# A change to a kernel

A Trainium2 kernel in raw Bass. Each change is traced through the code before it is run; then its result is given, and at the end why.

## The inputs

The reference program's inputs, by name, type and shape:

~~~text
x: float32 [8, 128, 256]
ctx_1024: float32 [8, 128, 128]
fside_BxSx2_0: float32 [8, 128, 2]
mask_BxS2_bf1: bool [8, 128]
g_xattn: float32 [4]
g_ffn: float32 [4]
L0_xattn_Wq: float32 [256, 2048]
L0_xattn_Wk: float32 [128, 2048]
L0_xattn_Wv: float32 [128, 2048]
L0_xattn_Wo: float32 [2048, 256]
L0_xattn_gq: float32 [128]
L0_xattn_gk: float32 [128]
L0_ffn_gate_W_packed: int32 [2048, 128]
L0_ffn_gate_scales: float32 [2048, 8]
L0_ffn_up_W_packed: int32 [2048, 128]
L0_ffn_up_scales: float32 [2048, 8]
L0_ffn_down_W_packed: int32 [256, 1024]
L0_ffn_down_scales: float32 [256, 64]
L1_xattn_Wq: float32 [256, 256]
L1_xattn_bq: float32 [256]
L1_xattn_Wk: float32 [128, 256]
L1_xattn_bk: float32 [256]
L1_xattn_Wv: float32 [128, 256]
L1_xattn_bv: float32 [256]
L1_xattn_Wkv_dca: float32 [128, 512]
L1_xattn_bkv_dca: float32 [512]
L1_xattn_qn_w: float32 [16]
L1_xattn_qn_b: float32 [16]
L1_xattn_kn_w: float32 [16]
L1_xattn_kn_b: float32 [16]
L1_xattn_kn_dca_w: float32 [16]
L1_xattn_kn_dca_b: float32 [16]
L1_xattn_Wo: float32 [256, 256]
L1_xattn_bo: float32 [256]
L1_ffn_input2: float32 [256, 256]
L1_ffn_scale: float32 []
L1_ffn_scale1: float32 []
L2_xattn_Wq: float32 [256, 2048]
L2_xattn_Wk: float32 [128, 1024]
L2_xattn_Wv: float32 [128, 1024]
L2_xattn_Wo: float32 [2048, 256]
L2_ffn_wq_gate: int32 [704, 256]
L2_ffn_s_gate: float32 [704]
L2_ffn_wq_up: int32 [704, 256]
L2_ffn_s_up: float32 [704]
L2_ffn_wq_down: int32 [256, 704]
L2_ffn_s_down: float32 [256]
L3_xattn_Wq: float32 [256, 256]
L3_xattn_Wkv: float32 [128, 512]
L3_xattn_Wout: float32 [256, 256]
L3_xattn_bout: float32 [256]
L3_ffn_gate_w: float32 [16, 256]
L3_ffn_w1: float32 [16, 256, 176]
L3_ffn_w2: float32 [16, 176, 256]
L3_ffn_sw1: float32 [1, 256, 176]
L3_ffn_sw2: float32 [1, 176, 256]
~~~

## The kernel

This version passes the check below. Parts that the changes do not touch are left out, as marked.

~~~python
from contextlib import ExitStack
import concourse.bass as bass
from concourse import mybir
F32 = mybir.dt.float32
BF16 = mybir.dt.bfloat16
I32 = mybir.dt.int32
U32 = mybir.dt.uint32
U8 = mybir.dt.uint8
ALU = mybir.AluOpType
ACT = mybir.ActivationFunctionType
AX = mybir.AxisListType.X
P = 128
B = 8
CB = 4
CT = CB * P
# ... lines 16 to 19 left out
HEADS = 16
MOE_H = 176
EXPERTS = 16
MOE_ALL = (EXPERTS + 1) * MOE_H
HID2 = 704
NEG = 1e30
RSQRT_SEED = float(0x5F3759DF)
def tile_sizes(total):
    return [min(P, total - i) for i in range(0, total, P)]
TILES = {1: tile_sizes(2048), 5: tile_sizes(HID2), 7: tile_sizes(MOE_ALL)}
FFN_BASE = {n: sum(len(TILES[m // 2]) for m in range(n) if m // 2 in TILES) for n in range(STAGES)}
DOWN_BASE = {n: FFN_BASE[n] - sum(m // 2 in TILES for m in range(n)) for n in range(STAGES)}
TURN_LAG, OUT_LAG = 4, 5
class Narrow:
    def __init__(self, s):
        self.s = s
        self.hd = 16 if s == 2 else 8
        self.heads = P // self.hd
        self.keys = 112 if s == 2 else 128
        self.scale = float(self.hd) ** -0.5
        self.groups = self.heads // 4
# ... lines 41 to 47 stand in the diff
        self.turn_steps = {mid: (1, 0), mid + 2: (1, 1), late: (2, 0), late + 2: (2, 1)}
    def turned_copy(self, gi):
        if gi < 5 * B:
            return "scalar", gi + 1
        gi -= 5 * B
        return ("scalar", 5 * B + gi // 2 + 1) if gi % 2 else ("vector", gi // 2 + 1)
    def spread(self, t, f):
        if self.s == 2:
            return "gpsimd", 2 * t + f + 1
        return ("gpsimd", 2 * B + t + 1) if f else ("vector", t + 1)
    def steps(self):
        for t in range(B):
            for k, (f, g) in enumerate(self.order):
                yield t, f, g, k, self.group_base + t * self.n + k
GATE_LEAD = {1: 0, 5: 0, 7: 8}
DOWN_LAG = 2
def build(nc, dram, out):
    with ExitStack() as ctx:
        def sb(name, shape, dt=F32):
            return ctx.enter_context(nc.sbuf_tensor(name, shape, dt))
        sems = {}
# ... lines 69 to 71 left out
        bank = [ctx.enter_context(nc.psum_tensor(f"bank{i}", [P, 512], F32)) for i in range(8)]
# ... lines 73 to 81 left out
        xT = sb("xT", [P, 2, 2, CT])
# ... lines 83 to 109 left out
        A = sb("A", [P, 10240])
        Bw = sb("Bw", [P, 12288])
        H = sb("H", [P, 8192])
        S = sb("S", [P, 5120])
        R = sb("R", [P, 4608])
        X = sb("X", [P, 1024])
# ... lines 116 to 132 left out
        mask_bias = R[:, 0:1024]
# ... lines 134 to 143 left out
        down_scale = R[:, 1024:1280]
        fp4_slot = [(R[:, 1024 * i:1024 * i + 512].bitcast(U32), R[:, 1024 * i + 512:1024 * i + 1024]) for i in range(3)]
        fp4_tmp = ring(R, 3072, 2)
        nq = {2: split(A[:, 0:512], "p (k n) -> p k n", k=2), 6: split(Bw[:, 4352:4864], "p (k n) -> p k n", k=2)}
# ... lines 148 to 160 left out
        q_bias, kv_bias = R[:, 0:256], R[:, 256:768]
        dca_bias = R[:, 768:1280]
        ln_w, ln_b = R[:, 1280:1312], R[:, 1312:1344]
        dca_lnw, dca_lnb = R[:, 1344:1360], R[:, 1360:1376]
        out_bias = {2: R[:, 1376:1632], 6: R[:, 1280:1536]}
        q_tok, q_tmp, dca_diff = S[:, 0:256], S[:, 512:768], S[:, 1024:1280]
        np_ring, npt_ring = ring(S, 2048, 6), ring(R, 3072, 2)
        nqT = ring(X, 0, 2, 256)
        n_out = X[:, 512:768]
        kbd = [H[:, 2048 * f:2048 * (f + 1)] for f in range(2)]
        vpad = [H[:, 4096 + 2048 * f:4096 + 2048 * (f + 1)] for f in range(2)]
        sel = R[:, 1536:1536 + MOE_ALL // 2].bitcast(BF16)
        comb_tok = split(R[:, 3072:3584], "p (b e) -> p b e", b=CB)
        combT = R[:, 3584:3840].bitcast(BF16)
# ... lines 175 to 179 left out
        v_chain, tg_ready = sem("v_chain"), sem("tg_ready")
# ... lines 181 to 184 left out
        ln_done, xT_mm, xT_cp = sem("ln_done"), sem("xT_mm"), sem("xT_cp")
        y_ready, resid_done, stored = sem("y_ready"), sem("resid_done"), sem("stored")
# ... lines 187 to 195 left out
        (n_q, n_tok, n_tr, n_qT, n_kbd_v, n_kbd_g, n_vpad, n_s, n_nb, n_ex, n_rs, n_pn, n_ptm, n_ptc_v, n_ptc_a,
         n_otm, n_otc, vpad_zero) = (
            sem("n_q"), sem("n_tok"), sem("n_tr"), sem("n_qT"), sem("n_kbd_v"), sem("n_kbd_g"), sem("n_vpad"),
# ... lines 199 to 204 left out
        NAR = {s: Narrow(s) for s in (2, 6)}
# ... lines 206 to 215 left out
        def _(sp):
# ... lines 217 to 234 left out
            for p in range(12):
# ... lines 236 to 240 left out
                load(scale,
                     dram[f"ff0_{name}_s"][:, cols].unsqueeze(1).broadcast_to([8, 16, 512]), f"fp4_{p % 3}")
            sp.wait_ge(fp4_done, 24)
            for dst, name in ((q_bias, "bq"), (kv_bias, "bkv"), (dca_bias, "bkv_dca"), (ln_w[:, 0:16], "qn_w"),
                              (ln_w[:, 16:32], "kn_w"), (ln_b[:, 0:16], "qn_b"), (ln_b[:, 16:32], "kn_b"),
# ... lines 246 to 282 left out
        def _(pe):
# ... lines 284 to 316 left out
            def wide(n):
# ... lines 318 to 335 left out
                pe.wait_ge(xT_cp, 2 * n + 2)
                for i in range(HEADS + 4):
                    if i < HEADS:
                        if i:
                            pe.wait_ge(q_sq if s == 0 else q_cp, base + i)
                        for f in range(2):
                            w = L0_wq[:, f, i * P:(i + 1) * P] if s == 0 else L2_m[:, f, i, :]
                            mm = nc.tensor.matmul(bank[0][:, :], w, xT[:, c, f, :], start=(f == 0), stop=(f == 1))
# ... lines 344 to 409 left out
            def context(n, i):
                s, c = n // 2 + 1, n % 2
                na = NAR[s]
# ... lines 413 to 416 left out
                bt = na.batch_base + CB * c + j
                if j:
                    pe.wait_ge(c_tok, bt)
                    if bt >= 2:
                        pe.wait_ge(c_kT, bt - 1)
# ... lines 422 to 426 left out
                if j < CB:
                    if bt == na.batch_base:
                        pe.wait_ge(ld["L1"] if s == 2 else ld["ff2"], 80 if s == 2 else 128)
                    if bt:
                        pe.wait_ge(c_v, bt)
                    if c and j == 0:
                        pe.wait_ge(xT_cp, 2 * n + 2)
                    nc.tensor.matmul(bank[4][:, :], ctxT[:, CB * c + j, :], nkv[s], start=True, stop=True)\
                        .then_inc(c_kv, 1)
            def dca(n, i):
                if n == 2 and i in DCA_V_STEPS:
                    b = DCA_V_STEPS.index(i)
                    if b == 0:
                        pe.wait_ge(ld["L1"], 80)
                        pe.wait_ge(dca_copied, 2)
                    else:
                        pe.wait_ge(dca_ready, b)
                    if b >= 2:
                        pe.wait_ge(c_kT, b // 2)
                    nc.tensor.matmul(bank[5][:, 0:256], dca_ctx8[:, b, :], dca_w[:, 256:512],
                                     start=True, stop=True).then_inc(dca_mm, 1)
                if n == 3 and i == 0:
                    pe.wait_ge(xT_cp, 8)
                    nc.tensor.matmul(bank[5][:, 0:256], dca_ctx, dca_w[:, 0:256], start=True, stop=True)\
                        .then_inc(dca_mm, 1)
                if n == 3 and i == 4:
                    pe.wait_ge(dca_norm, 1)
# ... lines 454 to 459 stand in the diff
                if s == 1:
                    pe.wait_ge(fp4_done, 24)
                elif s == 5:
                    pe.wait_ge(ff2_cast, 3)
                else:
                    pe.wait_ge(ld["moe1"], 16)
                    pe.wait_ge(ld["ff2"], 128)
                pe.wait_ge(xT_cp, 2 * n + 2)
                if s == 7:
                    for b in range(CB):
                        for f in range(2):
                            mm = nc.tensor.matmul(bank[2][:, b * 16:(b + 1) * 16], xT[:, c, f, b * P:(b + 1) * P],
                                                  router_w[:, f, :], start=(f == 0), stop=(f == 1))
                    mm.then_inc(r_mm, 1)
                size = len(tiles)
                for i in range(size + lead + DOWN_LAG):
                    if i < size:
                        w = tiles[i]
                        if i >= 2:
                            pe.wait_ge(g_act, base + i - 1)
                        for f in range(2):
                            mm = nc.tensor.matmul(bank[i % 2][0:w, :], ff_gate[s][:, f, i * P:i * P + w],
                                                  xT[:, c, f, :], start=(f == 0), stop=(f == 1))
                        mm.then_inc(g_mm, 1)
                    m = i - lead
                    if 0 <= m < size:
# ... lines 486 to 489 left out
                                mm = nc.tensor.transpose(bank[3][:, b * P:(b + 1) * P], comb_tok[:, b, :], ident)
                            mm.then_inc(r_tr, 1)
                            pe.wait_ge(r_combT, n - 13)
                        if m >= 2:
                            pe.wait_ge(h_done, base + m - 1)
                        if s == 7:
                            mm = nc.tensor.matmul(bank[2 + m % 2][0:w, :], sel[:, m * P:m * P + w], combT[:, :],
                                                  start=True, stop=True)
                        else:
                            for f in range(2):
                                mm = nc.tensor.matmul(bank[2 + m % 2][0:w, :], ff_up[s][:, f, m * P:m * P + w],
                                                      xT[:, c, f, :], start=(f == 0), stop=(f == 1))
                        mm.then_inc(u_mm, 1)
                    if s in (1, 5):
                        if s == 1:
                            dca(n, i)
                        context(n, i)
                    if m == size and n + 1 < STAGES:
                        if s in (1, 5):
                            pe.wait_ge(c_v, NAR[s + 1].batch_base + CB * c + CB)
                            pe.wait_ge(c_kT, NAR[s + 1].batch_base + CB * c + CB)
# ... lines 511 to 516 stand in the diff
                        if m == 0:
                            pe.wait_ge(resid_done, 2 * n)
                        for b in range(CB):
                            mm = nc.tensor.matmul(bank[6 + b // 2][:, (b % 2) * D:(b % 2 + 1) * D],
                                                  h_ring[m % 3][0:w, b * P:(b + 1) * P], ff_down[s][0:w, m, :],
                                                  start=(m == 0 and b % 2 == 0), stop=(m == size - 1),
                                                  skip_group_check=True)
                            if m == size - 1 and b % 2:
                                mm.then_inc(y_ready, 1)
                            elif m < size - 1 and b == CB - 1:
                                mm.then_inc(d_mm, 1)
            def fp8(n):
                pe.wait_ge(xT_cp, 2 * n + 2)
                pe.wait_ge(w8_ready, 1)
                pe.wait_ge(resid_done, 2 * n)
                for j in range(2):
                    for b in (2 * j, 2 * j + 1):
                        for f in range(2):
                            mm = nc.tensor.matmul(bank[6 + j][:, (b % 2) * D:(b % 2 + 1) * D],
                                                  xqT[:, f, b * P:(b + 1) * P], w8[:, f, :],
                                                  start=(f == 0), stop=(f == 1))
                    mm.then_inc(y_ready, 1)
# ... lines 539 to 555 stand in the diff
                    if bt:
                        pe.wait_ge(n_qT, bt)
                    if t == CB // 2 + 1:
                        pe.wait_ge(xT_cp, 2 * n + 4)
                    for f in range(2):
                        mm = nc.tensor.transpose(bank[2][:, f * P:(f + 1) * P], q_tok[:, f * P:(f + 1) * P], ident)
                    mm.then_inc(n_tr, 1)
                def finish(t):
                    pe.wait_ge(n_otc, na.batch_base + t + 1)
                    for f in range(2):
                        if f == 0 and t % 2 == 0:
                            pe.wait_ge(resid_done, 2 * n + max(t // 2 - 1, 0))
                        mm = nc.tensor.matmul(bank[6 + t // 2 % 2][:, (t % 2) * D:(t % 2 + 1) * D],
                                              n_out[:, f * P:(f + 1) * P], nout[s][:, f, :],
                                              start=(f == 0), stop=(f == 1))
# ... lines 571 to 578 stand in the diff
                        bt = na.batch_base + t
                        pe.wait_ge(n_qT, bt + 1)
                        if gi >= 2:
                            pe.wait_ge(n_ex, gi - 1)
                        dst = bank[3 + gi % 2]
                        if f == "dca":
                            for ff in range(2):
                                mm = nc.tensor.matmul(dst[:, ff * P:(ff + 1) * P], nqT[bt % 2][:, ff * P:(ff + 1) * P],
                                                      kdca[:, ff, t, :, :], start=True, stop=True)
                        else:
                            who, count = na.spread(t, f)
                            pe.wait_ge(n_kbd_g if who == "gpsimd" else n_kbd_v, count)
                            w = 4 * na.keys
# ... lines 592 to 599 stand in the diff
                            pe.wait_ge(xT_cp, 2 * (n + m) + f)
                        transpose_x(n + m, f)
                    j = i - OUT_LAG - 1
                    if j >= 0 and steps[j][3] == na.n - 1:
                        finish(steps[j][0])
                    j = i - TURN_LAG
                    if 0 <= j < len(steps):
                        t, f, g, k, gi = steps[j]
                        pe.wait_ge(n_pn, gi + 1)
                        if gi:
                            who, count = na.turned_copy(gi - 1)
                            pe.wait_ge(n_ptc_a if who == "scalar" else n_ptc_v, count)
                        for u in range(2 if f == "dca" else 4):
                            w = P if f == "dca" else na.keys
                            mm = nc.tensor.transpose(bank[5][0:w, u * P:(u + 1) * P],
                                                     np_ring[gi % 6][:, u * w:(u + 1) * w], ident)
                        mm.then_inc(n_ptm, 1)
                    j = i - OUT_LAG
                    if 0 <= j < len(steps):
                        t, f, g, k, gi = steps[j]
                        bt = na.batch_base + t
                        dst = bank[0]
                        who, count = na.turned_copy(gi)
                        pe.wait_ge(n_ptc_a if who == "scalar" else n_ptc_v, count)
                        if k == 0:
                            if bt:
                                pe.wait_ge(n_otc, bt)
                        if f == "dca":
                            for ff in range(2):
                                mm = nc.tensor.matmul(dst[:, ff * P:(ff + 1) * P],
                                                      vdca[:, t, ff * P:(ff + 1) * P],
                                                      npt_ring[gi % 2][:, ff * P:(ff + 1) * P],
                                                      start=False, stop=True, skip_group_check=True)
                        else:
                            pe.wait_ge(n_vpad, 2 * bt + f + 1)
                            for u in range(4):
                                h = 4 * g + u
                                mm = nc.tensor.matmul(dst[:, f * P:(f + 1) * P],
                                                      vpad[f][0:na.keys, h * P:(h + 1) * P],
                                                      npt_ring[gi % 2][0:na.keys, u * P:(u + 1) * P],
                                                      start=(k == 0 and u == 0), stop=(h == na.heads - 1),
                                                      skip_group_check=True)
# ... lines 642 to 647 stand in the diff
                mm = nc.tensor.transpose(bank[4 + b // 4][:, (b % 4) * P:(b % 4 + 1) * P], ctx_tok[:, b, :], ident)
            mm.then_inc(ctxT_mm, 1)
            pe.wait_ge(ctxT_cp, 1)
            for n in range(STAGES):
                kind = KIND[n // 2]
                if n == 7:
                    pe.wait_ge(ld["L2"], 64)
                    weight_products(4)
                if kind == NARROW and n % 2:
                    continue
                if n in (7, 8):
                    for f in range(2):
                        transpose_x(n, f)
                {WIDE: wide, FFN: ffn, NARROW: narrow, FP8: fp8}[kind](n)
        @block.scalar
        def _(act):
            def copy_xT(n, f):
                act.wait_ge(xT_mm, 2 * n + f + 1)
                dst = xqT[:, f, :] if n // 2 == 3 else xT[:, n % 2, f, :]
                nc.scalar.activation(dst, bank[turn_bank(n, f)][:, :], ACT.Copy).then_inc(xT_cp, 1)
            def copy_products(which):
# ... lines 669 to 736 left out
            def ffn(n):
# ... lines 738 to 743 left out
                elif s == 5:
                    act.wait_ge(ld["late"], 64)
                ring_ = act_ring[s]
                for i in range(len(tiles) + 1):
                    if s in (1, 5):
                        first, every = (2, 3) if s == 1 else (0, 1)
                        j = (i - first) // every
                        if (i - first) % every == 0 and 1 <= j <= CB:
                            bt = NAR[s + 1].batch_base + CB * c + j
                            act.wait_ge(c_tr, bt)
# ... lines 754 to 765 left out
                    elif s == 5:
# ... lines 767 to 774 left out
            def narrow(n):
                s = n // 2
                na = NAR[s]
                def copy_qT(t):
                    bt = na.batch_base + t
                    act.wait_ge(n_tr, bt + 1)
                    nc.scalar.activation(nqT[bt % 2], bank[2][:, 0:256], ACT.Copy).then_inc(n_qT, 1)
                steps = list(na.steps())
                copy_qT(0)
                for i in range(len(steps) + OUT_LAG):
                    j = i - TURN_LAG
                    if 0 <= j < len(steps) and na.turned_copy(steps[j][4])[0] == "scalar":
                        t, f, g, k, gi = steps[j]
# ... lines 788 to 793 left out
                    if i < len(steps):
                        t, f, g, k, gi = steps[i]
# ... lines 796 to 812 left out
                    if 0 <= j < len(steps) and steps[j][3] == na.n - 1:
                        t, f, g, k, gi = steps[j]
                        act.wait_ge(n_otm, gi + 1)
                        nc.scalar.activation(n_out, bank[0][:, 0:256], ACT.Copy).then_inc(n_otc, 1)
                    if i < len(steps) and steps[i][3] == na.q_step and steps[i][0] + 1 < B:
                        copy_qT(steps[i][0] + 1)
# ... lines 819 to 827 left out
            for n in range(STAGES):
# ... lines 829 to 836 left out
                elif kind in (WIDE, FFN):
                    {WIDE: wide, FFN: ffn}[kind](n)
        @block.gpsimd
        def _(pool):
            def broadcast(ap, shape):
                return ap.unsqueeze(2).broadcast_to(shape)
# ... lines 843 to 865 left out
            def narrow(n):
                s = n // 2
                na = NAR[s]
                def pad_v(t, f):
                    bt = na.batch_base + t
                    if t == 0:
                        pool.wait_ge(c_v, na.batch_base + B)
# ... lines 873 to 879 left out
                def spread_k(t, f):
                    if t == 0:
                        pool.wait_ge(c_kT, na.batch_base + B)
# ... lines 883 to 885 left out
                    nc.gpsimd.tensor_tensor(
                        kbd[f][:, 0:na.heads * na.keys].rearrange("p (h k) -> p h k", h=na.heads),
                        kT_all[:, t, f, 0:na.keys].unsqueeze(1).broadcast_to(shape),
                        head_mask[s].unsqueeze(2).broadcast_to(shape), ALU.mult).then_inc(n_kbd_g, 1)
                steps = list(na.steps())
# ... lines 891 to 898 left out
                for i, (t, f, g, k, gi) in enumerate(steps):
# ... lines 900 to 910 left out
            for n in range(STAGES):
                if n in (2, 10):
                    pool.wait_ge(y_ready, 2 * n)
                    if n == 2:
# ... lines 915 to 917 left out
                        nc.gpsimd.tensor_copy(dca_ctx8.rearrange("p b (r k) -> p b r k", r=8),
                                              dca_keys.unsqueeze(2).broadcast_to([P, B, 8, 16])).then_inc(dca_copied, 1)
# ... lines 920 to 925 left out
                elif KIND[n // 2] == NARROW and n % 2 == 0:
                    narrow(n)
        @block.vector
        def _(dve):
            count = [0]
            def link(ins):
                count[0] += 1
                ins.then_inc(v_chain, 1)
                dve.wait_ge(v_chain, count[0])
# ... lines 935 to 938 left out
            def tt(o, a, b, op):
                return nc.vector.tensor_tensor(o, a, b, op)
# ... lines 941 to 945 left out
            def rsqrt(dst, v, scale, eps, width, ss_index=0):
                x, y, t = (newton[:, k, 0:width] for k in range(3))
                if ss_index:
                    ts(x, v, scale, eps, ALU.mult, ALU.add).then_inc(ss_read, 1)
                    dve.wait_ge(ss_read, ss_index)
                else:
                    link(ts(x, v, scale, eps, ALU.mult, ALU.add))
                link(ts(t.bitcast(I32), x.bitcast(I32), 1, None, ALU.logical_shift_right))
                link(ts(y.bitcast(I32), t.bitcast(I32), -1.0, RSQRT_SEED, ALU.mult, ALU.add))
                for k in range(3):
                    link(tt(t, y, y, ALU.mult))
                    link(stt(t, t, -0.5, x, ALU.mult, ALU.mult))
                    if k < 2:
                        link(stt(y, t, 1.5, y, ALU.add, ALU.mult))
                return stt(dst, t, 1.5, y, ALU.add, ALU.mult)
# ... lines 961 to 968 left out
            def moments(n, batches=range(CB)):
# ... lines 970 to 976 left out
                link(rsqrt(x_rstd[:, lo:hi], mv[:, lo:hi, 1], 1.0, 1e-5, hi - lo))
# ... lines 978 to 984 left out
                dve.wait_ge(v_chain, m)
            def normalise(n):
                centre_rows(n)
                nc.vector.nop().then_inc(ln_done, 1)
            def quantise_rows(n, batches):
                rows = xn[:, n % 2, batches[0]:batches[-1] + 1, :].rearrange("p b d -> p (b d)")
                w = rows.shape[-1]
                link(quantise(rows, q8_tmp[0][:, 0:w], q8_tmp[1][:, 0:w], scales8[:, 0:1]))
                if batches[-1] == CB - 1:
                    nc.vector.nop().then_inc(ln_done, 1)
            def layer_norm(n):
                moments(n)
                normalise(n)
            def residual(n, j):
                s, c = n // 2, n % 2
                dve.wait_ge(y_ready, 2 * n + j + 1)
                x = x_sb[:, CB * c + 2 * j:CB * c + 2 * j + 2, :]
                y = bank[6 + j][:, :].rearrange("p (b d) -> p b d", b=2)
                gate = tg[:, s // 2 + 4 * (s % 2):s // 2 + 4 * (s % 2) + 1]
                if s == 3:
                    gate = scales8[:, 2:3]
# ... lines 1006 to 1012 stand in the diff
                    t = X[:, 768:1024]
                    link(ts(t, out_bias[s], gate, None, ALU.mult))
                    link(tt(x, x, t.unsqueeze(1).broadcast_to([P, 2, D]), ALU.add))
                    i = stt(x, y, gate, x, ALU.mult, ALU.add)
                else:
                    i = stt(x, y, gate, x, ALU.mult, ALU.add)
                i.then_inc(resid_done, 1)
            def rsqrt_and_unpack(dst, v, scale, eps, width, ss_index, p, high):
                x, y, t = (newton[:, k, 0:width] for k in range(3))
                packed, block_scale = fp4_slot[p % 3]
                bits, biased = fp4_tmp[0], fp4_tmp[1]
                after = dve.wait_ge
                if not high:
                    after(ld[f"fp4_{p % 3}"], 32 * (p // 3 + 1))
                ts(x, v, scale, eps, ALU.mult, ALU.add).then_inc(ss_read, 1)
                u0 = mark(ts(bits.bitcast(I32), packed.bitcast(I32), 24 if high else 28, 6,
                             ALU.logical_shift_left, ALU.arith_shift_right))
                after(ss_read, ss_index)
                r1 = mark(ts(t.bitcast(I32), x.bitcast(I32), 1, None, ALU.logical_shift_right))
                after(v_chain, u0)
                u1 = mark(ts(bits.bitcast(U32), bits.bitcast(U32), 0x81C00000, None, ALU.bitwise_and))
# ... lines 1034 to 1059 left out
            def scale_keys0(a):
                dve.wait_ge(k_red, 16 * a + 16)
                flat = k_ss[:, :, :].rearrange("p h b -> p (h b)")
                rsqrt(flat, flat, 1.0 / P, 1e-5, 64).then_inc(k_rstd, 1)
                dve.wait_ge(k_rstd, a + 1)
                dve.wait_ge(k_cp, 16 * a + 16)
                for h in range(0, HEADS, 2):
                    v = heads[:, h, :].rearrange("p (b d) -> p b d", b=CB)
                    tt(v, v, k_ss[:, h, :].unsqueeze(2).broadcast_to([P, CB, P]), ALU.mult)\
                        .then_inc(k_scaled_v, 1)
            def wide(n):
# ... lines 1071 to 1076 left out
                elif n == 8:
# ... lines 1078 to 1081 left out
                for i in range(HEADS + 4):
                    h = i - 1
                    if 0 <= h < HEADS:
                        if s == 0:
# ... lines 1086 to 1090 left out
                            else:
                                link(rsqrt(q_rstd[:, h, :], ss, 1.0 / P, 1e-5, CB, base + h + 1))
# ... lines 1093 to 1132 left out
            def route_dve(n):
# ... lines 1134 to 1146 left out
                def in_top2(dst, v, tie, size, ra, rb):
                    shape = [P, CB, size, size]
                    other, own = v.unsqueeze(2).broadcast_to(shape), v.unsqueeze(3).broadcast_to(shape)
                    link(tt(ra, other, own, ALU.is_equal))
                    link(tt(ra, ra, tie.unsqueeze(1).broadcast_to(shape), ALU.mult))
# ... lines 1152 to 1159 left out
                link(tt(m.rearrange("p (g j) -> p g j", j=4), sg,
                        route[:, 2, 0:16].unsqueeze(2).broadcast_to([P, 16, 4]), ALU.mult))
# ... lines 1162 to 1173 left out
                link(tt(chosen, chosen, total.unsqueeze(2).broadcast_to([P, CB, 16]), ALU.mult))
                part = route[:, 5, 0:32].bitcast(BF16).rearrange("p (b e) -> p b e", b=CB)
                for q in range(3):
                    link(nc.vector.tensor_copy(part, chosen))
                    dst = comb_tok[:, :, 17 * q:17 * q + 16]
                    if q < 2:
                        link(nc.vector.tensor_copy(dst, part))
                        link(tt(chosen, chosen, dst, ALU.subtract))
                    else:
                        nc.vector.tensor_copy(dst, part).then_inc(r_comb, 1)
                dve.wait_ge(r_tr, k)
                nc.vector.tensor_copy(combT, bank[3][:, :]).then_inc(r_combT, 1)
            def ffn(n):
# ... lines 1187 to 1190 left out
                elif s == 5:
                    dve.wait_ge(ld["late"], 64)
                ring_ = act_ring[s]
                for i, w in enumerate(tiles):
# ... lines 1195 to 1204 left out
                    if s == 1:
                        j, part = divmod(i - 2, 3)
# ... lines 1207 to 1210 left out
                        if 0 <= j < CB and part < 2:
                            norm_k(c, j, part)
# ... lines 1213 to 1225 left out
            def norm_k(c, j, part):
                t = CB * c + j
                v = k_tok.rearrange("p (h d) -> p h d", d=16)
                if part == 0:
# ... lines 1230 to 1240 left out
                else:
                    rescale(v, 16, 1e-6, ln_w[:, 16:32].unsqueeze(1), ln_b[:, 16:32].unsqueeze(1), [P, 16, 16])\
                        .then_inc(c_tok, 1)
                    dve.wait_ge(c_tok, t + 1)
            def rope(dst, tmp, src, b):
                pairs = src.rearrange("p (h q e) -> p h q e", q=4, e=2)
                out_ = tmp.rearrange("p (h q e) -> p h q e", q=4, e=2)
                link(tt(dst.rearrange("p (h q) -> p h q", q=8), src.rearrange("p (h q) -> p h q", q=8),
                        cosx[:, b, :, :].rearrange("p q e -> p (q e)").unsqueeze(1).broadcast_to([P, 32, 8]),
                        ALU.mult))
                for e in range(2):
                    link(tt(out_[:, :, :, e], pairs[:, :, :, 1 - e],
                            sinx[:, b, :, e].unsqueeze(1).broadcast_to([P, 32, 4]), ALU.mult))
                return tt(dst, dst, tmp, ALU.add)
            def rope_k(c, j):
# ... lines 1256 to 1258 left out
                i = rope(k_tok, k_tmp, bank[4][:, 0:256], t)
# ... lines 1260 to 1262 left out
            def subtract_mean(v, mean, m):
                width = v.shape[-1]
                link(nc.vector.tensor_reduce(mean, v, AX, ALU.add))
                link(ts(mean, mean, -1.0 / width, None, ALU.mult))
                link(tt(v, v, mean.unsqueeze(2).broadcast_to([P, m, width]), ALU.add))
            def square_sum(v, t, total):
                link(tt(t, v, v, ALU.mult))
                link(nc.vector.tensor_reduce(total, t, AX, ALU.add))
            def weigh(v, rstd, w, b, shape):
                link(tt(v, v, rstd.unsqueeze(2).broadcast_to(shape), ALU.mult))
                link(tt(v, v, w.broadcast_to(shape), ALU.mult))
                return tt(v, v, b.broadcast_to(shape), ALU.add)
            def centre(v, t, m):
                mean = newton_wide[:, 0, 0:m]
                subtract_mean(v, mean, m)
                square_sum(v, t, mean)
            def rescale(v, m, eps, w, b, shape):
                mean, rstd = newton_wide[:, 0, 0:m], newton_wide[:, 1, 0:m]
                link(rsqrt(rstd, mean, 1.0 / v.shape[-1], eps, m))
                return weigh(v, rstd, w, b, shape)
            def dca_k_norm():
                dve.wait_ge(dca_mm, B + 1)
                link(tt(dca_tok, bank[5][:, 0:256], dca_bias[:, 0:256], ALU.add))
                v = dca_tok.rearrange("p (h d) -> p h d", d=16)
                centre(v, dca_tmp.rearrange("p (h d) -> p h d", d=16), 16)
                link(rescale(v, 16, 1e-6, dca_lnw.unsqueeze(1), dca_lnb.unsqueeze(1), [P, 16, 16]))
                nc.vector.nop().then_inc(dca_norm, 1)
            def dca_k_spread():
                dve.wait_ge(dca_tr, 1)
                for f in range(2):
                    src = bank[5][:, f * P:(f + 1) * P].rearrange("p (b k) -> p b k", b=B)
                    shape = [P, B, 8, 16]
                    tt(kdca[:, f, :, :, :], src.unsqueeze(2).broadcast_to(shape),
                       head_mask[2].unsqueeze(1).unsqueeze(3).broadcast_to(shape), ALU.mult).then_inc(dca_ready, 1)
            def dca_v(b):
                dve.wait_ge(dca_mm, b + 1)
# ... lines 1299 to 1329 stand in the diff
                    else:
                        dve.wait_ge(n_s, na.group_base + (t - 1) * na.n + (f + 1) * na.groups)
                    shape = [P, na.heads, na.keys]
                    tt(kbd[f][:, 0:na.heads * na.keys].rearrange("p (h k) -> p h k", h=na.heads),
                       kT_all[:, t, f, 0:na.keys].unsqueeze(1).broadcast_to(shape),
                       head_mask[s].unsqueeze(2).broadcast_to(shape), ALU.mult).then_inc(n_kbd_v, 1)
# ... lines 1336 to 1346 stand in the diff
                        dve.wait_ge(n_s, gi + 1)
                        m, w = (16, 16) if f == "dca" else (4, na.keys)
                        sc = bank[3 + gi % 2][:, 0:m * w].rearrange("p (h k) -> p h k", h=m)
                        top = n_max[:, gi % 6, 0:m]
                        link(nc.vector.tensor_reduce(top, sc, AX, ALU.max))
                        if f == "dca":
                            tt(dca_diff.rearrange("p (h k) -> p h k", h=16), sc,
                               top.unsqueeze(2).broadcast_to([P, 16, 16]), ALU.subtract).then_inc(n_nb, 1)
                        else:
                            ts(top, top, -na.scale, None, ALU.mult).then_inc(n_nb, 1)
                    j = i - 1
                    if 0 <= j < len(steps):
                        t, f, g, k, gi = steps[j]
                        dve.wait_ge(n_ex, gi + 1)
                        m = 16 if f == "dca" else 4
                        total = n_sum[:, gi % 6, 0:m]
                        if f == "dca":
                            link(nc.vector.tensor_reduce(
                                total, np_ring[gi % 6][:, 0:256].rearrange("p (h k) -> p h k", h=16), AX, ALU.add))
                        nc.vector.reciprocal(total, total).then_inc(n_rs, 1)
                    for part in range(5):
                        j = i - OUT_LAG - 1 - part
                        if not 0 <= j < len(steps) or steps[j][3] != na.n - 1 or steps[j][0] % 2 == 0:
                            continue
                        t = steps[j][0]
                        m, pair = n + 2 + t // CB, (t % CB - 1, t % CB)
                        if part == 0:
                            residual(n + t // CB, t // 2 % 2)
                        elif part == 1:
                            dve.wait_ge(resid_done, 2 * n + 1 + t // 2)
                            moments(m, pair)
                        elif part == 2:
                            centre_rows(m, pair)
                            if s == 6 and pair[1] == CB - 1:
                                nc.vector.nop().then_inc(ln_done, 1)
                        elif s == 2:
                            quantise_rows(m, pair[part - 3:part - 2])
                    if i == 2:
                        moments(n + 1)
                    if i == 4:
                        normalise(n + 1)
                    j = i - TURN_LAG
                    if 0 <= j < len(steps) and na.turned_copy(steps[j][4])[0] == "vector":
                        t, f, g, k, gi = steps[j]
                        dve.wait_ge(n_ptm, gi + 1)
                        if gi >= 2:
                            dve.wait_ge(n_otm, gi - 1)
                        w, m = (P, 256) if f == "dca" else (na.keys, 512)
# ... lines 1395 to 1403 stand in the diff
            newton_wide = trig[:, 0:2, :]
            nc.vector.memset(ones[:, :], 1.0).then_inc(ones_set, 1)
            dve.wait_ge(ld["x"], 16)
            layer_norm(0)
            dve.wait_ge(ld["rows"], 128)
            ts(gqk[:, 2:3], gqk[:, 0:1], gqk[:, 1:2], float(P) ** -0.5, ALU.mult, ALU.mult).then_inc(gqk_set, 1)
            ang, turns, args = trig[:, 0, :], trig[:, 1, :], trig[:, 2:4, :]
            for half, freq in enumerate((1.0, 0.01)):
                link(ts(ang.rearrange("p (b q e) -> p b q e", b=B, q=2)[:, :, :, half], fside[:, :, :], freq, None,
                        ALU.mult))
            magic = 1.5 * 2.0 ** 23
            link(ts(turns, ang, 1.0 / 6.283185307179586, magic, ALU.mult, ALU.add))
            link(ts(turns, turns, -magic, None, ALU.add))
            link(stt(ang, turns, -6.28125, ang, ALU.mult, ALU.add))
            link(stt(ang, turns, -(6.283185307179586 - 6.28125), ang, ALU.mult, ALU.add))
            link(ts(args[:, 1, :], ang, 1.5707963267948966, None, ALU.add))
            link(ts(turns, args[:, 1, :], 3.1415925, -6.283185307179586, ALU.is_gt, ALU.mult))
            link(tt(args[:, 1, :], args[:, 1, :], turns, ALU.add))
            link(ts(args[:, 1, :], args[:, 1, :], 3.1415925, -3.1415925, ALU.min, ALU.max))
            ts(args[:, 0, :], ang, 3.1415925, -3.1415925, ALU.min, ALU.max).then_inc(trig_arg, 1)
            dve.wait_ge(trig_sin, 1)
# ... lines 1425 to 1431 left out
            link(nc.vector.reciprocal(scales8[:, 2:4], scales8[:, 0:2]))
            link(tt(scales8[:, 2:3], scales8[:, 2:3], scales8[:, 3:4], ALU.mult))
            link(tt(scales8[:, 2:3], scales8[:, 2:3], tg[:, 5:6], ALU.mult))
            for n in range(STAGES):
                kind = KIND[n // 2]
                if n == 2:
                    dve.wait_ge(ld["L1rows"], 160)
                if kind == NARROW:
                    if n % 2 == 0:
                        narrow(n)
                    continue
                if kind == WIDE:
                    wide(n)
                elif kind == FFN:
                    ffn(n)
                if n == 0:
                    keys0(1, 0)
                    keys0(1, 1)
                    residual(0, 0)
                    keys0(1, 2)
                    keys0(1, 3)
# ... lines 1453 to 1458 stand in the diff
                    dve.wait_ge(resid_done, 2 * n + 2)
                    layer_norm(8)
def constants(np):
    c = np.zeros((128, 552), np.float32)
    p = np.arange(128)
    c[:, 0:128] = np.eye(128)
    c[:, 128:144] = p[:, None] // 8 == np.arange(16)
    c[:, 144:152] = p[:, None] // 16 == np.arange(8)
    c[:, 152:280] = p[:, None] // 16 == p[None, :] // 16
    for off, size in ((280, 16), (536, 4)):
        e = np.arange(size)
        c[:, off:off + size * size] = (e[None, :] < e[:, None]).reshape(1, -1)
    return c
def kernel(**inputs):
    import numpy as np
    import concourse.bacc as _bacc
    from concourse import mybir as _mybir
    from concourse.bass_utils import run_bass_kernel_spmd as _run
    v = {k: np.asarray(a) for k, a in inputs.items()}
    def by_rows(w, p=128):
        return w.reshape(-1, p, w.shape[-1]).transpose(1, 0, 2).reshape(p, -1)
# ... lines 1480 to 1525 left out
~~~

## The check

Each version is built for the chip and then run in the instruction-level simulator with its race detector on. The run must end, and the outputs must be finite and agree with the reference within bounds. A version can fail by a data race, a semaphore race, a deadlock, NaN or inf, wrong values, a read of memory that it has not written, or a refusal by the build. The simulator fills memory that was never written with NaN and refuses most reads of bytes that still belong to an earlier tile. The race detector takes semaphore waits and drains, with what follows from them, as order. Queue order serves between TensorE's matmuls and transposes, except in the row-tile case below; on another engine it does not order a compute instruction's write after an earlier compute instruction's read, whatever the distance. It also counts as data races, when nothing orders them, two engines on one PSUM bank and 32-partition quadrant, reads included; two matmuls from different row tiles of one tiling mode into one bank and quadrant; and two Pool instructions in which different Q7 cores both read or both write the same 16 partitions, the cores being counted from each operand's start partition. A wait on an engine's compute instruction covers its earlier compute instructions. Most reads of SBUF or PSUM bytes last written under another tensor's name are refused, padding included.

## Change 1, to the kernel above

~~~diff
--- before.py
+++ after.py
@@ -41,7 +41,7 @@
         order = [(f, g) for f in range(2) for g in range(self.groups)]
         self.order = order + [("dca", 0)] * (s == 2)
         self.n = len(self.order)
-        self.q_step = 4
+        self.q_step = 3
         self.batch_base = 0 if s == 2 else B
         self.group_base = 0 if s == 2 else 5 * B
         mid, late = CB * self.n // 2, CB * self.n + 3 * self.n
@@ -454,6 +454,16 @@
                     for f in range(2):
                         mm = nc.tensor.transpose(bank[5][:, f * P:(f + 1) * P], dca_tok[:, f * P:(f + 1) * P], ident)
                     mm.then_inc(dca_tr, 1)
+            def project(n, t):
+                bt = NAR[n // 2].batch_base + t
+                if bt:
+                    pe.wait_ge(n_tok, bt)
+                if t % CB == 0:
+                    pe.wait_ge(xT_cp, 2 * n + 2 + 2 * (t // CB))
+                for f in range(2):
+                    mm = nc.tensor.matmul(bank[1][:, 0:256], xT[:, t // CB, f, (t % CB) * P:(t % CB + 1) * P],
+                                          nq[n // 2][:, f, :], start=(f == 0), stop=(f == 1))
+                mm.then_inc(n_q, 1)
             def ffn(n):
                 s, c = n // 2, n % 2
                 base, tiles, lead = FFN_BASE[n], TILES[s], GATE_LEAD[s]
@@ -511,6 +521,8 @@
                         for f in range(2):
                             transpose_x(n + 1, f)
                     m -= DOWN_LAG
+                    if m == size - 1 and s in (1, 5) and c:
+                        project(n + 1, 0)
                     if m >= 0:
                         w = tiles[m]
                         pe.wait_ge(h_done, base + m + 1)
@@ -539,17 +551,6 @@
             def narrow(n):
                 s = n // 2
                 na = NAR[s]
-                pe.wait_ge(xT_cp, 2 * n + 2)
-                def project(t):
-                    bt = na.batch_base + t
-                    if bt:
-                        pe.wait_ge(n_tok, bt)
-                    if t == CB:
-                        pe.wait_ge(xT_cp, 2 * n + 4)
-                    for f in range(2):
-                        mm = nc.tensor.matmul(bank[1][:, 0:256], xT[:, t // CB, f, (t % CB) * P:(t % CB + 1) * P],
-                                              nq[s][:, f, :], start=(f == 0), stop=(f == 1))
-                    mm.then_inc(n_q, 1)
                 def turn(t):
                     bt = na.batch_base + t
                     pe.wait_ge(n_tok, bt + 1)
@@ -571,8 +572,8 @@
                     if t % 2:
                         mm.then_inc(y_ready, 1)
                 steps = list(na.steps())
-                project(0)
                 turn(0)
+                project(n, 1)
                 for i in range(len(steps) + OUT_LAG + 1):
                     if i < len(steps):
                         t, f, g, k, gi = steps[i]
@@ -592,8 +593,6 @@
                             mm = nc.tensor.matmul(dst[:, 0:w], nqT[bt % 2][:, f * P:(f + 1) * P],
                                                   kbd[f][:, g * w:(g + 1) * w], start=True, stop=True)
                         mm.then_inc(n_s, 1)
-                        if k == 0 and t + 1 < B:
-                            project(t + 1)
                     if i in na.turn_steps:
                         m, f = na.turn_steps[i]
                         if (m, f) != (1, 0):
@@ -642,6 +641,8 @@
                         mm.then_inc(n_otm, 1)
                     if i < len(steps) and steps[i][3] == na.q_step and steps[i][0] + 1 < B:
                         turn(steps[i][0] + 1)
+                        if steps[i][0] + 2 < B:
+                            project(n, steps[i][0] + 2)
             pe.wait_ge(ld["const"], 16)
             pe.wait_ge(ld["ctx"], 16)
             for b in range(B):
@@ -1006,7 +1007,7 @@
                 if s == 5:
                     if j:
                         dve.wait_ge(resid_done, 2 * n + 1)
-                    t = X[:, 0:512].rearrange("p (b d) -> p b d", b=2)
+                    t = R[:, 4096:4608].rearrange("p (b d) -> p b d", b=2)
                     link(tt(t, y, down_scale.unsqueeze(1).broadcast_to([P, 2, D]), ALU.mult))
                     i = stt(x, t, gate, x, ALU.mult, ALU.add)
                 elif s in (2, 6):
@@ -1299,31 +1300,31 @@
                 link(tt(vdca[:, b, :], bank[5][:, 0:256], dca_bias[:, 256:512], ALU.add))
                 v = vdca[:, b, :].rearrange("p (f k) -> p f k", f=2)
                 tt(v, v, dca_mask.unsqueeze(1).broadcast_to([P, 2, P]), ALU.mult).then_inc(dca_ready, 1)
+            def tokens(s, t, part):
+                bt = NAR[s].batch_base + t
+                if part == 0:
+                    dve.wait_ge(n_q, bt + 1)
+                    if bt:
+                        dve.wait_ge(n_tr, bt)
+                v = q_tok.rearrange("p (h d) -> p h d", d=16)
+                mean, rstd = newton_wide[:, 0, 0:16], newton_wide[:, 1, 0:16]
+                if s == 2 and part == 0:
+                    link(tt(q_tok, bank[1][:, 0:256], q_bias, ALU.add))
+                    subtract_mean(v, mean, 16)
+                elif s == 2 and part == 1:
+                    square_sum(v, q_tmp.rearrange("p (h d) -> p h d", d=16), mean)
+                elif s == 2 and part == 2:
+                    link(rsqrt(rstd, mean, 1.0 / 16, 1e-6, 16))
+                elif s == 2:
+                    weigh(v, rstd, ln_w[:, 0:16].unsqueeze(1), ln_b[:, 0:16].unsqueeze(1),
+                          [P, 16, 16]).then_inc(n_tok, 1)
+                    dve.wait_ge(n_tok, bt + 1)
+                elif part == 0:
+                    rope(q_tok, q_tmp, bank[1][:, 0:256], t).then_inc(n_tok, 1)
+                    dve.wait_ge(n_tok, bt + 1)
             def narrow(n):
                 s = n // 2
                 na = NAR[s]
-                def tokens(t, part):
-                    bt = na.batch_base + t
-                    if part == 0:
-                        dve.wait_ge(n_q, bt + 1)
-                        if bt:
-                            dve.wait_ge(n_tr, bt)
-                    v = q_tok.rearrange("p (h d) -> p h d", d=16)
-                    mean, rstd = newton_wide[:, 0, 0:16], newton_wide[:, 1, 0:16]
-                    if s == 2 and part == 0:
-                        link(tt(q_tok, bank[1][:, 0:256], q_bias, ALU.add))
-                        subtract_mean(v, mean, 16)
-                    elif s == 2 and part == 1:
-                        square_sum(v, q_tmp.rearrange("p (h d) -> p h d", d=16), mean)
-                    elif s == 2 and part == 2:
-                        link(rsqrt(rstd, mean, 1.0 / 16, 1e-6, 16))
-                    elif s == 2:
-                        weigh(v, rstd, ln_w[:, 0:16].unsqueeze(1), ln_b[:, 0:16].unsqueeze(1),
-                              [P, 16, 16]).then_inc(n_tok, 1)
-                        dve.wait_ge(n_tok, bt + 1)
-                    elif part == 0:
-                        rope(q_tok, q_tmp, bank[1][:, 0:256], t).then_inc(n_tok, 1)
-                        dve.wait_ge(n_tok, bt + 1)
                 def spread_k(t, f):
                     if t == 0:
                         dve.wait_ge(c_kT, na.batch_base + B)
@@ -1336,11 +1337,10 @@
                 steps = list(na.steps())
                 if s == 2:
                     dve.wait_ge(w8_ready, 1)
-                for part in range(4):
-                    tokens(0, part)
                 own = [f for f in range(2) if na.spread(0, f)[0] == "vector"]
                 for f in own:
                     spread_k(0, f)
+                tokens(s, 1, 0)
                 for i in range(len(steps) + OUT_LAG + 6):
                     if i < len(steps):
                         t, f, g, k, gi = steps[i]
@@ -1395,9 +1395,10 @@
                         nc.vector.tensor_copy(npt_ring[gi % 2][0:w, 0:m], bank[5][0:w, 0:m]).then_inc(n_ptc_v, 1)
                     if i < len(steps):
                         t, f, g, k, gi = steps[i]
+                        later, part = divmod(i + 1, na.n)
+                        if later + 1 < B and part <= 3:
+                            tokens(s, later + 1, part)
                         if t + 1 < B:
-                            if k <= 3:
-                                tokens(t + 1, k)
                             for f in own:
                                 if k == min((f + 1) * na.groups, na.n - 1):
                                     spread_k(t + 1, f)
@@ -1453,6 +1454,9 @@
                     scale_keys0(1)
                     residual(0, 1)
                 else:
+                    if n in (3, 11):
+                        for part in range(4):
+                            tokens((n + 1) // 2, 0, part)
                     residual(n, 0)
                     residual(n, 1)
                 if n == 6:
~~~

### Trace

Step 1. Hunks in order.
- `q_step` goes 4 to 3: it sets the step of `turn` (PE) and `copy_qT` (ACT).
- `project` moves out of `narrow` on PE and takes `(n, t)`: bank 1, `xT`, `nq`, semaphores n_tok, xT_cp, n_q.
- The PE `ffn` issues `project(n + 1, 0)` at down tile size-1 for s 1 and 5, c = 1.
- The PE `narrow` loses its opening xT_cp wait and its local `project`. It opens with `turn(0)`, `project(n, 1)`.
- The `k == 0` project goes; `project(n, t + 2)` follows `turn(t + 1)`.
- The s = 5 residual scratch moves from X[0:512] to R[4096:4608].
- `tokens` moves out of the DVE `narrow`; `tokens(s, 1, 0)` precedes the loop.
- The parts in the loop run one step ahead, through `divmod(i + 1, na.n)`.
- After `ffn(3)` and `ffn(11)`, DVE runs all parts of token block 0 before `residual`.

Step 2. Does `project(4, 0)` have its input? In `ffn(3)`, size 16 and lead 0, `transpose_x(4, f)` is issued at i = 16. The project comes at i = 17, where m = 15. It waits `xT_cp >= 2*4+2+0 = 10`, both copies of stage 4. In stage 11 size is 6, and the wait is 26. `xT` slot 0 is the slot of stages 4 and 12. The removed opening wait had the same value, so the new `project` carries it.

Step 3. Can that wait lock? It sits before the last down tile, so before the final y_ready. The copies need the transposes, which need ln_done of stage 4. The PE has already issued the transposes before the final down tile, so the stage 4 norm did not depend on y_ready of stage 3. The printed DVE tail holds only `layer_norm(8)`; the norm for stage 4 lies in omitted DVE code before `residual(3, 0)`. The ACT place of `copy_xT(4, f)` is left out too. No cycle appears in printed lines.

Step 4. Who still reads bank 1 when `project` writes it? Gate tile 15 (tile 5 in stage 11) went to bank 1 through `bank[i % 2]`. The PE has waited for g_act only to base+14, and the last `h_done` wait comes after the project. The wait on xT_cp is an ACT increment. If ACT copies stage 4's xT after gate activation 15, that wait covers the bank read. The PE issues gate 15 before these transposes, and an ACT order with the copy first would be unusual, but the line is unseen. The write itself is legal: [128, 256] fp32 in one bank, with `start=(f == 0)`, so the Trainium skill's PSUM rule of `first_mm` clearing a whole bank hits no open group there.

Step 5. Are the weights present? `nq[2]` is A[0:512], `nq[6]` is Bw[4352:4864]. The old `narrow` had no load wait before its first project. The PE waits on L1 80 or ff2 128 precede, and ACT and DVE waits on late 64 are inherited through g_act and h_done. The new place skips just the final h_done wait and the last down tile's matmuls, which add no load.

Step 6. DVE block 0 at n = 3. `tokens(2, 0, 0)` waits n_q 1, reads bank 1 and `q_bias`. `ld["L1rows"] >= 160` was waited at n = 2. Parts 0 to 3 end in n_tok 1. At n = 11, bt = 8: n_q 9, n_tr 8, then `rope`, n_tok 9. PE reaches the project before the final down tile without waiting for DVE's residual, so no cycle through y_ready.

Step 7. Which bytes do these early tokens overwrite? `q_tok` is S[0:256], `q_tmp` is S[512:768]. The final down matmuls may still read `h_ring[m % 3]`, whose definition is left out; an overlap would race. `np_ring` begins at S 2048 and leaves these low columns apart, but that proves nothing for h_ring. Also, `dve.wait_ge(w8_ready, 1)` used to stand before the stage 4 tokens and now stands after block 0. It may protect something unseen. It still precedes `quantise_rows`, the printed user of `q8_tmp`. If w8 staging lies in low S, there is a race; no printed line shows it.

Step 8. Why does the residual scratch move? `nqT` is X[0:512]. After n_tok 9 the PE may run `turn(0)` and ACT `copy_qT(0)` may write X[0:256] while DVE is in `residual(11, j)`. With t at R[4096:4608] these bytes are apart. Width is 512, inside R's 4608. `npt_ring` ends at 4096, `out_bias[6]` at 1536, `sel` at 3032, `combT` at 3840. The linked multiply writes t before `stt` reads it. For j = 1 the wait on resid_done orders the reuse. Stage 3's residual uses no X scratch.

Step 9. Narrow start. `turn(0)` waits n_tok bt+1 and writes bank 2. The last up tiles in banks 2 and 3 were read by DVE in `ffn`, before its tokens, so n_tok covers them. `project(4, 1)` waits n_tok 1, which covers the bank 1 read of block 0. DVE `tokens(s, 1, 0)` waits n_q 2 and n_tr 1: it overwrites `q_tok` only after the transposes read it.

Step 10. Loop for s = 2, n = 5. DVE i = 0, 1, 2 run parts 1, 2, 3 of block 1, giving n_tok 2. PE step 3 runs `turn(1)` (n_tok 2, n_qT 1), then `project(4, 2)` (n_tok 2). DVE i = 4 gives divmod(5, 5) = (1, 0), hence `tokens(2, 2, 0)`: n_q 3, n_tr 2, both from PE step 3. Last: i = 29 gives block 7 part 0; PE `project` for 7 is at t = 5, k = 3, step 28. i = 32 ends n_tok 8, and `turn(7)` is at step 33. For s = 6, n = 8: i = 7 starts block 2, project at step 3; part 0 of block 7 at i = 47, project at step 43. Each block gets one n_q and one n_tok. `later + 1 < B` stops at 7.

Step 11. Middle trip and `q_step`. `turn_steps` has (1,1) at step 12 for s = 2 and 18 for s = 6. `turn(3)` waits xT_cp 2n+4 and now falls at 13 and 19, still after those transposes. `project(n, 4)` follows and asks the same value. ACT's `copy_qT(3)` is now at 13 too. A lock follows if ACT copies the step-12 turn only after its `copy_qT` of iteration 13. The ACT copy lines are left out; a copy in iteration 12 itself closes it, and the step-12 wait for the (1,0) copy already requires ACT to be prompt.

Step 12. Bank reads with overlap. Residuals 3 and 11 read banks 6 and 7 while narrow begins. `finish(0)` waits `resid_done >= 2*n`, so it does not overwrite them. Banks 3, 4, 5 and 0 follow `turn(0)`, n_qT and the spreads, after the ffn readers. The first ACT write of `np_ring` waits n_nb, behind DVE's wait on n_s, a PE instruction behind the last down matmuls.

Step 13. Weighing. The printed counts, banks and the moved scratch all agree. Possible faults, all on unseen lines: a DVE write to low S against h_ring or w8 staging (race), gate tile 15 against bank 1 (race), and the ACT copy place (deadlock). The riskiest new access is the bank 1 write in `ffn`, closed by `pe.wait_ge(xT_cp, 2 * n + 2 + 2 * (t // CB))` if ACT's copies follow its gate tiles. The forecast is a pass, with a data race as the main alternative.

Verdict before the run: it passes the check (chance of passing: 66 in 100).

### Result

The version passed the check.

## Why change 1 passed

A near version failed with a data race:

~~~text
RaceCondition: Single-core race (core 0)
WRITE(X) without proper synchronization with prior op WRITE(X) which is DVE instruction #1929, but this WRITE is only synchronized with DVE instructions through #1928.
Prior Instruction I-12070 : DVE TensorTensor wait:S[y_ready]>=23 out=[dt.float32@X_set:[[1024, 128], [1, 512]]] in=[dt.float32@bank6_set:[[512, 128], [1, 512]], dt.float32@R_set+1024:[[4608, 128], [0, 2], [1, 256]]] op=AluOpType.mult  update:S[v_chain]++1
Current Instruction I-7001 : ACT Activation wait:S[n_tr]>=9 out=[dt.float32@X_set:[[1024, 128], [1, 256]]] in=[dt.float32@bank2_set:[[512, 128], [1, 256]], 0, 1, 0] func=ActivationFunctionType.Copy  update:S[n_qT]++1
~~~

From that version to this one:

~~~diff
--- before.py
+++ after.py
@@ -1008,5 +1008,5 @@
                     if j:
                         dve.wait_ge(resid_done, 2 * n + 1)
-                    t = X[:, 0:512].rearrange("p (b d) -> p b d", b=2)
+                    t = R[:, 4096:4608].rearrange("p (b d) -> p b d", b=2)
                     link(tt(t, y, down_scale.unsqueeze(1).broadcast_to([P, 2, D]), ALU.mult))
                     i = stt(x, t, gate, x, ALU.mult, ALU.add)
~~~

The easiest place to break was DVE's new order at stage 11: `tokens((n + 1) // 2, 0, part)` now runs before `residual(n, 0)`. Block 0 of s = 6 has bt = 8. Its `rope` raises n_tok to 9, which releases PE's `turn(0)`; n_tr reaches 9, and ACT's `copy_qT(0)` writes `nqT[0]`, X[0:256]. Nothing in that chain waits for the residual.

The line that keeps this right is `t = R[:, 4096:4608]`. The near version kept `t = X[:, 0:512]`. Its message names the j = 0 multiply of stage 11 (`y_ready` >= 2*11 + 0 + 1 = 23), writing X[0:512], against the ACT copy with `n_tr` >= 9, writing X[0:256]. ACT was ordered only through DVE #1928; the multiply is #1929.

In the kernel before the change the X scratch was safe: block 0's tokens ran in `narrow`, after both residuals, so the n_tok wait covered them.

The new scratch clears the named R ranges: `npt_ring` ends at 4096, `down_scale` at 1280, and 4608 is R's width. The deciding rule, from the check and the message, is that a wait on an engine's compute instruction covers its earlier compute instructions, not later ones.

The trace in hindsight. The forecast was right. Step 8 decided it: it predicted the pair that the near version's message names, `nqT` against the residual scratch, and closed it with the moved slice. 

Step 3 left open where the stage 4 norm and ACT's copy stand; step 4 called one ACT order "unusual"; step 5 rested on inherited waits; step 7 did not know `h_ring` or the w8 staging; step 9 took the ffn readers of banks 2 and 3, step 11 ACT's copy place, and step 12 the `np_ring` writer from left-out lines. The pass settles for the checker the doubts about low S, bank 1 and the ACT copy; the passing version has none of these faults there. It settles nothing about the chip.

To carry over. When a block that signals another engine is moved ahead of work on its own queue, list the buffers which that signal lets the other engine overwrite, and check that the work now behind the signal no longer uses them.
